# A change to a kernel

A Trainium2 kernel in raw Bass. Each change is traced through the code before it is run; then its result is given, and at the end why.

## The inputs

From the reference program:

~~~python
kernel_name = 'mk_flamingo_gated_d1_seqx_r4_48e99e'
~~~

The reference program's inputs, by name, type and shape:

~~~text
x: float32 [4, 1024, 256]
ctx_1024: float32 [4, 77, 256]
_lenS2: int32 [4]
g_xattn: float32 [1]
g_ffn: float32 [1]
L0_xattn_W: float32 [256, 256]
L0_xattn_b: float32 [256]
L0_ffn_router_w: float32 [8, 256]
L0_ffn_w_gate: float32 [8, 512, 256]
L0_ffn_w_up: float32 [8, 512, 256]
L0_ffn_w_down: float32 [8, 256, 512]
~~~

## The kernel

This version passes the check below.

~~~python
import concourse.bass as bass
from concourse import mybir
from contextlib import ExitStack
F32 = mybir.dt.float32
F32R = mybir.dt.float32r
BF16 = mybir.dt.bfloat16
I32 = mybir.dt.int32
U32 = mybir.dt.uint32
ALU = mybir.AluOpType
ACT = mybir.ActivationFunctionType
AX = mybir.AxisListType
P = 128
BATCH, SEQ, D = 4, 1024, 256
CTX = 77
NE, HID, TOPK = 8, 512, 2
N = BATCH * SEQ
DC, HC = D // P, HID // P
G = 4
GROUPS = N // (G * P)
HALF = GROUPS // 2
NT = N // P
QT = SEQ // P
KR = 96
OW = D + NE
EPS = 1e-5
MASKED = -float(2 ** 100)
REGION = N + P
TILES = (TOPK * N - NE) // P + NE
SPARE = TILES - TOPK * N // P
ROW = D + 1 + NE
TOK, CW = D, D + 1
XR = 4
TURNS = (TILES - 2) // XR
DOWN = 2 * HID
HALVES, HW = DC, DOWN + HC // DC * D
PIECE = HALVES * HW // XR
EARLY = 6
def moe_flamingo(nc, x, xT, ctx_rows, ctxT, lens, g_x, g_f, w_rows, wT, b_row, b_col, router, weights, out):
    sorted_rows = nc.dram_tensor("sorted_rows", (NE * REGION + SPARE * P, ROW), F32, kind="Internal").ap()
    es = ExitStack()
    with es:
        def sb(name, shape, dt=F32, stack=es):
            return stack.enter_context(nc.sbuf_tensor(name, shape, dt))
        def pb(name, shape, stack):
            return stack.enter_context(nc.psum_tensor(name, shape, F32))
        def sem(name):
            return es.enter_context(nc.semaphore(name))
        ident = sb("ident", [P, P])
        gates = sb("gates", [P, 2])
        tile_expert = sb("tile_expert", [1, TILES], I32)
        tile_row = sb("tile_row", [1, TILES], I32)
        pad_row = sb("pad_row", [1, NE], I32)
        skewed = sb("skewed", [1, 1], I32)
        pad_tile = sb("pad_tile", [P, ROW])
        lo = ExitStack()
        raw = [sb(f"raw{h}", [P, NE, HW], F32, lo) for h in range(HALVES)]
        lo.close()
        w_low = [sb(f"w_low{h}", [P, NE * HW], F32R) for h in range(HALVES)]
        w_high0 = sb("w_high0", [P, NE * HW], F32R)
        a = ExitStack()
        xg = sb("xg", [P, 2, G, D], F32, a)
        x2 = sb("x2", [P, 2, G, D], F32, a)
        xTg = sb("xTg", [P, 2, DC, G * P], F32, a)
        pay = sb("pay", [P, 2, G, ROW], F32, a)
        kr = sb("kr", [KR, BATCH, D], F32, a)
        krT = sb("krT", [P, BATCH, DC, KR], F32, a)
        ctxT_sb = sb("ctxT_sb", [P, DC, BATCH * CTX], F32, a)
        w_sb = sb("w_sb", [P, DC, D], F32, a)
        wT_sb = sb("wT_sb", [P, DC, OW], F32, a)
        brow = sb("brow", [1, OW], F32, a)
        bcol = sb("bcol", [P, DC], F32, a)
        ones_row = sb("ones_row", [1, CTX], F32, a)
        vw = sb("vw", [CTX, BATCH, OW], F32, a)
        kst = sb("kst", [KR, BATCH, 6], F32, a)
        kmv = sb("kmv", [KR, BATCH, 2], F32, a)
        lens_i = sb("lens_i", [P, BATCH], I32, a)
        lens_f = sb("lens_f", [P, BATCH], F32, a)
        graw = sb("graw", [P, 2], F32, a)
        kpos = sb("kpos", [P, CTX], F32, a)
        qpos = sb("qpos", [P, QT], F32, a)
        kmask = sb("kmask", [P, BATCH * CTX], F32, a)
        qmask = sb("qmask", [P, NT], F32, a)
        tri = sb("tri", [P, P], BF16, a)
        ones = sb("ones", [P, P], BF16, a)
        iota_e = sb("iota_e", [P, NE], F32, a)
        region = sb("region", [P, NE], F32, a)
        tok = sb("tok", [P, NT], I32, a)
        st1 = sb("st1", [P, G, 6], F32, a)
        mv1 = sb("mv1", [P, G, 2], F32, a)
        sm = sb("sm", [P, 2, G, CTX], F32, a)
        mx = sb("mx", [P, G], F32, a)
        ve = sb("ve", [P, 2, 2 * G], F32, a)
        lnv = sb("lnv", [P, 2 * G], F32, a)
        rt0 = sb("rt0", [P, 2 * G], F32, a)
        rt0sq = sb("rt0sq", [P, 2 * G], F32, a)
        rt0v = sb("rt0v", [P, 2 * G], F32, a)
        rt0c = sb("rt0c", [P, 2 * G], F32, a)
        rt = sb("rt", [P, 2, 2 * G], F32, a)
        nb = sb("nb", [P, 2, G], F32, a)
        sr = sb("sr", [P, 2, G, NE], F32, a)
        ex = sb("ex", [P, 2, G, CTX], F32, a)
        rs = sb("rs", [P, 2, G], F32, a)
        eT = sb("eT", [CTX, G * P], F32, a)
        rg = sb("rg", [P, G], F32, a)
        rgt = sb("rgt", [P, G], F32, a)
        lg0 = sb("lg0", [P, G, NE], F32, a)
        lg1 = sb("lg1", [P, G, NE], F32, a)
        lg = sb("lg", [P, G, NE], F32, a)
        st2 = sb("st2", [P, G, 6], F32, a)
        mv2 = sb("mv2", [P, G, 2], F32, a)
        rstd2 = sb("rstd2", [P, 2, G], F32, a)
        nmr2 = sb("nmr2", [P, 2, G], F32, a)
        m8 = sb("m8", [P, G, NE], F32, a)
        mi = sb("mi", [P, G, NE], U32, a)
        oh = sb("oh", [P, TOPK, G, NE], F32, a)
        picks = sb("picks", [P, G, NE], BF16, a)
        npicks = sb("npicks", [P, NE], F32, a)
        carry = sb("carry", [P, NE], BF16, a)
        dl = sb("dl", [P, G], F32, a)
        ed = sb("ed", [P, G], F32, a)
        ed1 = sb("ed1", [P, G], F32, a)
        rw = sb("rw", [P, G], F32, a)
        wk = sb("wk", [P, TOPK, G], F32, a)
        cw = sb("cw", [P, TOPK, G, NE], F32, a)
        place = sb("place", [P, G, NE], F32, a)
        po = sb("po", [P, TOPK, G, NE], F32, a)
        slot = sb("slot", [P, 2, TOPK, G], I32, a)
        need = sb("need", [1, NE], F32, a)
        start = sb("start", [1, NE], F32, a)
        skew_f = sb("skew_f", [1, 1], F32, a)
        soon = sb("soon", [1, NE], F32, a)
        J = sb("J", [1, TILES], F32, a)
        cnt = sb("cnt", [1, NE], F32, a)
        nti = sb("nti", [1, NE], I32, a)
        nts = sb("nts", [1, NE], I32, a)
        ntf = sb("ntf", [1, NE], F32, a)
        cum = sb("cum", [1, NE], F32, a)
        one8 = sb("one8", [1, NE], F32, a)
        past = sb("past", [1, TILES, NE], F32, a)
        pastn = sb("pastn", [1, TILES, NE], F32, a)
        tex = sb("tex", [1, TILES], F32, a)
        before = sb("before", [1, TILES], F32, a)
        rel = sb("rel", [1, TILES], F32, a)
        rel128 = sb("rel128", [1, TILES], F32, a)
        S = pb("S", [P, 2, 512], a)
        ET = pb("ET", [P, 512], a)
        R = pb("R", [P, 512], a)
        O = pb("O", [P, G, 512], a)
        a.close()
        w_high = [w_high0, sb("w_high1", [P, NE * HW], F32R)]
        xt = sb("xt", [P, XR, ROW])
        xtT = sb("xtT", [P, 2, 2, D], F32R)
        hid = sb("hid", [P, 2, HID])
        hT = sb("hT", [P, 2, HID], F32R)
        y = sb("y", [P, 2, D])
        XT = pb("XT", [P, 2, 512], es)
        GT = pb("GT", [P, 512], es)
        UP = pb("UP", [P, 512], es)
        HT = pb("HT", [P, 512], es)
        Y = pb("Y", [P, 2, 512], es)
        kr_zeroed = sem("kr_zeroed")
        small_loaded = sem("small_loaded")
        pool_consts = sem("pool_consts")
        pads_ready = sem("pads_ready")
        setup_steps = sem("setup_steps")
        keys_centred = sem("keys_centred")
        krT_ready = sem("krT_ready")
        krT_copied = sem("krT_copied")
        wr_ready = sem("wr_ready")
        wr_copied = sem("wr_copied")
        vw_ready = sem("vw_ready")
        vw_copied = sem("vw_copied")
        gates_ready = sem("gates_ready")
        raw_loaded = sem("raw_loaded")
        raw_late = sem("raw_late")
        dve_steps = sem("dve_steps")
        var_ready = sem("var_ready")
        ln_ready = sem("ln_ready")
        rsqrt_ready = sem("rsqrt_ready")
        scores_ready = sem("scores_ready")
        scores_free = sem("scores_free")
        negmax_ready = sem("negmax_ready")
        exp_ready = sem("exp_ready")
        expT_ready = sem("expT_ready")
        expT_copied = sem("expT_copied")
        attn_ready = sem("attn_ready")
        attn_used = sem("attn_used")
        bias2_ready = sem("bias2_ready")
        rows_normed = sem("rows_normed")
        gap_ready = sem("gap_ready")
        gap_exp_ready = sem("gap_exp_ready")
        picks_ready = sem("picks_ready")
        ranks_ready = sem("ranks_ready")
        slots_ready = sem("slots_ready")
        counts_ready = sem("counts_ready")
        table_steps = sem("table_steps")
        tables_ready = sem("tables_ready")
        pads_written = sem("pads_written")
        tileT_ready = sem("tileT_ready")
        tile_high = sem("tile_high")
        tile_low = sem("tile_low")
        gate_ready = sem("gate_ready")
        silu_ready = sem("silu_ready")
        up_ready = sem("up_ready")
        hidden_ready = sem("hidden_ready")
        hiddenT_ready = sem("hiddenT_ready")
        hidden_high = sem("hidden_high")
        hidden_low = sem("hidden_low")
        down_ready = sem("down_ready")
        y_ready = sem("y_ready")
        y_added = sem("y_added")
        weight_high = sem("weight_high")
        weight_low = sem("weight_low")
        passed_sp = sem("passed_sp")
        passed_pool = sem("passed_pool")
        passed_dve = sem("passed_dve")
        x_loaded = [sem(f"x_loaded{i}") for i in range(2)]
        xT_loaded = [sem(f"xT_loaded{i}") for i in range(2)]
        x2_stored = [sem(f"x2_stored{i}") for i in range(2)]
        scattered = [sem(f"scattered{i}") for i in range(2)]
        tile_loaded = [sem(f"tile_loaded{i}") for i in range(XR)]
        SCATTERED0 = 16 * TOPK * G
        X2_STORED0 = 16
        Y_READY0 = 2
        Y_ADDED0 = 16 * 2
        SMALL = 16 * (BATCH + 9)
        STEPS = 26
        def turns(eng, turn):
            with eng.Fori(0, HALF - 1) as i:
                turn(2 * i, 0, i, 2)
                turn(2 * i + 1, 1, i, 2)
            turn(GROUPS - 2, 0, HALF - 1, 1)
            turn(GROUPS - 1, 1, HALF - 1, 0)
        block = es.enter_context(nc.Block())
        @block.sync
        def _(sp):
            x_v = x.rearrange("(n p) d -> p n d", p=P)
            out_v = out[0:N, :].rearrange("(n p) d -> p n d", p=P)
            xT_v = xT.rearrange("(c p) n -> p c n", p=P)
            def load_x(g, r):
                sp.dma_start(xg[:, r], x_v[:, bass.ds(g * G, G), :]).then_inc(x_loaded[r], 16)
            def load_xT(g, r):
                sp.dma_start(xTg[:, r], xT_v[:, :, bass.ds(g * (G * P), G * P)]).then_inc(xT_loaded[r], 16)
            def load_weights(e, done):
                for h in range(HALVES):
                    sp.dma_start(raw[h][:, bass.ds(e, 1), :].rearrange("p e n -> p (e n)"),
                                 weights[bass.ds(e, 1), :, h].rearrange("e p n -> p (e n)")).then_inc(done, 16)
            def small(dst, src):
                sp.dma_start(dst, src).then_inc(small_loaded, 16)
            sp.sem_inc(x2_stored[0], X2_STORED0)
            sp.sem_inc(x2_stored[1], X2_STORED0)
            sp.wait_ge(kr_zeroed, 1)
            small(kr[0:CTX, :, :], ctx_rows.rearrange("b k d -> k b d"))
            for b in range(BATCH):
                small(kr[CTX:CTX + NE, b, :], router)
            small(graw[:, 0:1], g_x.to_broadcast([P, 1]))
            small(graw[:, 1:2], g_f.to_broadcast([P, 1]))
            small(lens_i[:], lens.to_broadcast([P, BATCH]))
            small(w_sb[:], w_rows.rearrange("(c p) d -> p c d", p=P))
            small(bcol[:], b_col)
            small(ctxT_sb[:], ctxT.rearrange("(c p) k -> p c k", p=P))
            small(wT_sb[:, :, 0:D], wT.rearrange("(c p) d -> p c d", p=P))
            small(brow[0:1, 0:D], b_row)
            for g in range(2):
                load_x(g, g)
                load_xT(g, g)
            def turn(k, r, i, behind):
                if behind > 1:
                    sp.wait_ge(scores_ready, k + 1)
                    load_xT(k + 2, r)
                sp.wait_ge(attn_used, k + 1)
                sp.dma_start(out_v[:, bass.ds(k * G, G), :], x2[:, r]).then_inc(x2_stored[r], 16)
                if behind > 1:
                    load_x(k + 2, r)
                    load_weights(k, raw_loaded)
            turns(sp, turn)
            for e in range(EARLY, NE):
                load_weights(e, raw_late)
            sp.wait_ge(tables_ready, 1)
            for e in range(NE):
                at = sp.value_load(pad_row[0:1, e:e + 1], min_val=0, max_val=NE * REGION - P)
                sp.dma_start(sorted_rows[bass.ds(at, P), :], pad_tile[:]).then_inc(pads_written, 16)
            sp.wait_ge(pads_written, 16 * NE)
            for r in range(2):
                sp.wait_ge(scattered[r], SCATTERED0 + 16 * TOPK * G * HALF)
                sp.wait_ge(x2_stored[r], 16 * HALF + X2_STORED0)
            sp.wait_ge(y_added, Y_ADDED0)
            def load_tile(j, s):
                at = sp.value_load(tile_row[0:1, bass.ds(j, 1)], min_val=0,
                                   max_val=NE * REGION + (SPARE - 1) * P)
                sp.dma_start(xt[:, s], sorted_rows[bass.ds(at, P), :]).then_inc(tile_loaded[s], 16)
            for s in range(XR):
                load_tile(s, s)
            with sp.Fori(1, TILES // XR) as i:
                for s in range(XR):
                    sp.wait_ge(y_added, 16 * (XR * i + s - XR + 1) + Y_ADDED0)
                    load_tile(XR * i + s, s)
            for j in range(TILES // XR * XR, TILES):
                sp.wait_ge(y_added, 16 * (j - XR + 1) + Y_ADDED0)
                load_tile(j, j % XR)
            sp.wait_ge(y_added, 16 * TILES + Y_ADDED0)
        @block.gpsimd
        def _(pool):
            nc.gpsimd.memset(ident[:], 1.0)
            nc.gpsimd.memset(tri[:], 1.0)
            nc.gpsimd.memset(ones[:], 1.0)
            nc.gpsimd.memset(pad_tile[:], 0.0)
            nc.gpsimd.memset(one8[:], 1.0).then_inc(pool_consts, 1)
            pool.wait_ge(pool_consts, 1)
            nc.gpsimd.affine_select(out=ident[:], in_=ident[:], pattern=[[-1, P]], compare_op=ALU.is_equal,
                                    fill=0.0, base=0, channel_multiplier=1)
            nc.gpsimd.affine_select(out=tri[:], in_=tri[:], pattern=[[1, P]], compare_op=ALU.is_gt,
                                    fill=0.0, base=0, channel_multiplier=-1)
            for ramp, step, count, by_partition in ((kpos, 1, CTX, 0), (qpos, P, QT, 1), (iota_e, 1, NE, 0),
                                                    (region, REGION, NE, 0), (J, 1, TILES, 0), (tok, P, NT, 1),
                                                    (need, XR, NE, 0)):
                nc.gpsimd.iota(ramp[:], [[step, count]], base=1 if ramp is need else 0,
                               channel_multiplier=by_partition,
                               allow_small_or_imprecise_dtypes=True).then_inc(pool_consts, 1)
            nc.gpsimd.iota(pad_tile[:, TOK:TOK + 1].bitcast(I32), [[1, 1]], base=N,
                           channel_multiplier=1).then_inc(pads_ready, 1)
            pool.wait_ge(pads_ready, 1)
            spare = sorted_rows[NE * REGION:, :].rearrange("(k p) c -> p k c", p=P)
            for r, tiles in enumerate(((0, SPARE // 2), (SPARE // 2, SPARE))):
                count = tiles[1] - tiles[0]
                nc.gpsimd.dma_start(spare[:, tiles[0]:tiles[1], :],
                                    pad_tile[:].unsqueeze(1).to_broadcast([P, count, ROW])
                                    ).then_inc(scattered[r], SCATTERED0)
            nc.gpsimd.dma_start(out[N:N + P, :], pad_tile[:, 0:D]).then_inc(y_added, Y_ADDED0)
            def turn(k, r, i, behind):
                pool.wait_ge(rows_normed, k + 1)
                pool.wait_ge(slots_ready, k + 1)
                pool.sem_inc(passed_pool)
                for t in range(G):
                    for e in range(TOPK):
                        nc.gpsimd.indirect_dma_start(
                            out=sorted_rows,
                            out_offset=bass.IndirectOffsetOnAxis(ap=slot[:, r, e, t:t + 1], axis=0),
                            in_=pay[:, r, t, :], in_offset=None).then_inc(scattered[r], 16)
            turns(pool, turn)
            def add(j, s):
                pool.wait_ge(y_ready, j + 1 + Y_READY0)
                pool.wait_ge(y_added, 16 * j + Y_ADDED0)
                pool.sem_inc(passed_pool)
                nc.gpsimd.indirect_dma_start(
                    out=out, out_offset=bass.IndirectOffsetOnAxis(ap=xt[:, s, TOK:TOK + 1].bitcast(I32), axis=0),
                    in_=y[:, s % 2, :], in_offset=None, compute_op=ALU.add).then_inc(y_added, 16)
            with pool.Fori(0, TILES // XR) as i:
                for s in range(XR):
                    add(XR * i + s, s)
            for j in range(TILES // XR * XR, TILES):
                add(j, j % XR)
        @block.scalar
        def _(act):
            act.sem_inc(y_ready, Y_READY0)
            act.wait_ge(small_loaded, SMALL)
            nc.scalar.activation(gates[:], graw[:], ACT.Tanh).then_inc(gates_ready, 1)
            nc.scalar.preload_act_table_set("natural_log_exp_and_others")
            for b in range(BATCH):
                act.wait_ge(krT_ready, b + 1)
                nc.scalar.copy(krT[:, b], O[:, b, 0:DC * KR].rearrange("p (c k) -> p c k", c=DC)).then_inc(krT_copied, 1)
            act.wait_ge(wr_ready, 1)
            nc.scalar.copy(brow[0:1, D:OW], R[0:1, 0:NE])
            nc.scalar.copy(wT_sb[:, :, D:OW], ET[:, 0:DC * NE].rearrange("p (c k) -> p c k", c=DC)).then_inc(wr_copied, 1)
            for b in range(BATCH):
                act.wait_ge(vw_ready, b + 1)
                nc.scalar.copy(vw[:, b], O[0:CTX, b, 0:OW]).then_inc(vw_copied, 1)
            def inverse_sqrt(k, r):
                act.wait_ge(var_ready, k + 2)
                nc.scalar.activation(lnv[:], ve[:, r], ACT.Ln).then_inc(ln_ready, 1)
                act.wait_ge(ln_ready, k + 2)
                nc.scalar.activation(rt0[:], lnv[:], ACT.Exp, scale=-0.5).then_inc(rsqrt_ready, 1)
            def exponentials(g, q):
                act.wait_ge(negmax_ready, g + 1)
                for t in range(G):
                    last = nc.scalar.activation(ex[:, q, t], sm[:, q, t], ACT.Exp, bias=nb[:, q, t:t + 1],
                                                scale=rt[:, 1 - q, t:t + 1], accum_out=rs[:, q, t:t + 1])
                last.then_inc(exp_ready, 1)
            def copy_expT(g):
                act.wait_ge(expT_ready, g + 1)
                nc.scalar.copy(eT[:], ET[0:CTX, :]).then_inc(expT_copied, 1)
            inverse_sqrt(-1, 1)
            exponentials(0, 0)
            copy_expT(0)
            def turn(k, r, i, behind):
                def norm(t):
                    return nc.scalar.activation(pay[:, r, t, 0:D], x2[:, r, t], ACT.Identity,
                                                bias=nmr2[:, r, t:t + 1], scale=rstd2[:, r, t:t + 1])
                inverse_sqrt(k, r)
                if behind > 0:
                    exponentials(k + 1, 1 - r)
                act.wait_ge(gap_ready, k + 1)
                nc.scalar.activation(ed[:], dl[:], ACT.Exp).then_inc(gap_exp_ready, 1)
                act.wait_ge(bias2_ready, k + 1)
                act.wait_ge(scattered[r], 16 * TOPK * G * i + SCATTERED0)
                norm(0)
                norm(1)
                if behind > 0:
                    copy_expT(k + 1)
                norm(2)
                norm(3)
                nc.scalar.copy(pay[:, r, :, TOK].bitcast(I32), tok[:, bass.ds(k * G, G)]).then_inc(rows_normed, 1)
            turns(act, turn)
            def cut_high(e, h, at, size):
                return nc.scalar.copy(w_high[h][:, bass.ds(e * HW + at, size)],
                                      raw[h][:, bass.ds(e, 1), at:at + size].rearrange("p e n -> p (e n)"))
            def cut_all_high(e):
                for h in range(HALVES):
                    last = cut_high(e, h, 0, HW)
                last.then_inc(weight_high, 1)
            act.wait_ge(raw_loaded, 16 * HALVES * EARLY)
            cut_all_high(0)
            def tile_highs(j, s):
                act.wait_ge(tileT_ready, j + 1)
                nc.scalar.copy(xtT[:, s % 2, 0], XT[:, s % 2, 0:D]).then_inc(tile_high, 1)
            def silu(j, s):
                act.wait_ge(gate_ready, j + 1)
                nc.scalar.activation(hid[:, s % 2], GT[:], ACT.Silu).then_inc(silu_ready, 1)
            def hidden_highs(j):
                act.wait_ge(hiddenT_ready, j + 1)
                nc.scalar.copy(hT[:, 0], HT[:]).then_inc(hidden_high, 1)
            def weigh(j, s, e):
                act.wait_ge(down_ready, j + 1)
                act.wait_ge(y_added, 16 * (j - 1) + Y_ADDED0)
                nc.scalar.mul(y[:, s % 2], Y[:, s % 2, 0:D], xt[:, s, bass.ds(e + CW, 1)]).then_inc(y_ready, 1)
            act.wait_ge(tables_ready, 1)
            is_skewed = act.value_load(skewed[:], min_val=0, max_val=1)
            with act.If(is_skewed == 1):
                act.wait_ge(raw_late, 16 * HALVES * (NE - EARLY))
                for e in range(1, NE):
                    cut_all_high(e)
            tile_highs(0, 0)
            tile_highs(1, 1)
            silu(0, 0)
            def turn(j, s, after=2, piece_of=None):
                e = act.value_load(tile_expert[0:1, bass.ds(j, 1)], min_val=0, max_val=NE - 1)
                if after > 0:
                    silu(j + 1, s + 1)
                hidden_highs(j)
                if after > 1:
                    tile_highs(j + 2, s + 2)
                if piece_of is not None:
                    with act.If(is_skewed == 0):
                        cut_high(piece_of, s * PIECE // HW, s * PIECE % HW, PIECE).then_inc(weight_high, 1)
                weigh(j, s, e)
            with act.Fori(0, EARLY - 1) as i:
                for s in range(XR):
                    turn(XR * i + s, s, piece_of=i + 1)
            act.wait_ge(raw_late, 16 * HALVES * (NE - EARLY))
            with act.Fori(EARLY - 1, NE - 1) as i:
                for s in range(XR):
                    turn(XR * i + s, s, piece_of=i + 1)
            with act.Fori(NE - 1, TURNS) as i:
                for s in range(XR):
                    turn(XR * i + s, s)
            for j in range(TURNS * XR, TILES):
                turn(j, j % XR, TILES - 1 - j)
        @block.vector
        def _(dve):
            tt, ts, stt = nc.vector.tensor_tensor, nc.vector.tensor_scalar, nc.vector.scalar_tensor_tensor
            def per_expert(v):
                return v.unsqueeze(2).to_broadcast([P, G, NE])
            def per_tile(v):
                return v.unsqueeze(1).to_broadcast([P, G, NE])
            nc.vector.memset(kr[:], 0.0).then_inc(kr_zeroed, 1)
            nc.vector.memset(carry[:], 0.0)
            nc.vector.memset(ve[:], 1.0)
            nc.vector.memset(ones_row[:], 1.0).then_inc(setup_steps, 1)
            dve.wait_ge(setup_steps, 1)
            dve.wait_ge(small_loaded, SMALL)
            for b in range(BATCH):
                last = nc.vector.bn_stats(kst[:, b], kr[:, b])
            last.then_inc(setup_steps, 1)
            dve.wait_ge(setup_steps, 2)
            for b in range(BATCH):
                last = nc.vector.bn_aggr(kmv[:, b], kst[:, b])
            last.then_inc(setup_steps, 1)
            dve.wait_ge(setup_steps, 3)
            for b in range(BATCH):
                ts(kr[:, b], kr[:, b], kmv[:, b, 0:1], None, ALU.subtract).then_inc(keys_centred, 1)
            nc.vector.tensor_copy(lens_f[:], lens_i[:]).then_inc(setup_steps, 1)
            dve.wait_ge(setup_steps, 4)
            dve.wait_ge(pool_consts, 8)
            for b in range(BATCH):
                ts(kmask[:, b * CTX:(b + 1) * CTX], kpos[:], lens_f[:, b:b + 1], MASKED, ALU.is_ge, ALU.mult)
                last = ts(qmask[:, b * QT:(b + 1) * QT], qpos[:], lens_f[:, b:b + 1], None, ALU.is_ge)
            last.then_inc(setup_steps, 1)
            dve.wait_ge(setup_steps, 5)
            dve.wait_ge(gates_ready, 1)
            base = [0, 0]
            def mark(ins):
                base[1] += 1
                ins.then_inc(dve_steps, 1)
                return base[1]
            def after(step):
                dve.wait_ge(dve_steps, base[0] + step)
            def statistics(st, source):
                for t in range(G):
                    last = nc.vector.bn_stats(st[:, t], source[:, t])
                return last
            def aggregates(mv, st):
                dve.sem_inc(passed_dve)
                for t in range(G):
                    last = nc.vector.bn_aggr(mv[:, t], st[:, t])
                return last
            def variances(out_, mv):
                return ts(out_, mv[:, :, 1], EPS, float(D), ALU.add, ALU.mult)
            def masked_scores(g, q, b):
                dve.wait_ge(scores_ready, g + 1)
                for t in range(G):
                    last = stt(out=sm[:, q, t], in0=kmask[:, bass.ds(b * CTX, CTX)],
                               scalar=qmask[:, bass.ds(g * G + t, 1)],
                               in1=S[:, q, t * KR:t * KR + CTX], op0=ALU.mult, op1=ALU.add)
                return last
            def router_part(q):
                nc.vector.tensor_copy(
                    sr[:, q], S[:, q, 0:G * KR].rearrange("p (t k) -> p t k", t=G)[:, :, CTX:CTX + NE]
                ).then_inc(scores_free, 1)
            def refine(k, r):
                dve.wait_ge(rsqrt_ready, k + 2)
                after(mark(tt(out=rt0sq[:], in0=rt0[:], in1=rt0[:], op=ALU.mult)))
                after(mark(tt(out=rt0v[:], in0=rt0sq[:], in1=ve[:, r], op=ALU.mult)))
                after(mark(ts(rt0c[:], rt0v[:], -0.5, 1.5, ALU.mult, ALU.add)))
                return mark(tt(out=rt[:, r], in0=rt0c[:], in1=rt0[:], op=ALU.mult))
            def negated_maxima(q):
                stt(out=nb[:, q], in0=mx[:], scalar=-1.0, in1=rt[:, 1 - q, 0:G],
                    op0=ALU.mult, op1=ALU.mult).then_inc(negmax_ready, 1)
            dve.wait_ge(x_loaded[0], 16)
            after(mark(statistics(st1, xg[:, 0])))
            after(mark(aggregates(mv1, st1)))
            variances(ve[:, 1, 0:G], mv1).then_inc(var_ready, 1)
            scores0 = mark(masked_scores(0, 0, 0))
            router_part(0)
            after(scores0)
            nc.vector.tensor_reduce(mx[:], sm[:, 0], axis=AX.X, op=ALU.max)
            after(refine(-1, 1))
            negated_maxima(0)
            base[0] = base[1]
            first = base[0]
            def turn(k, r, i, behind):
                base[0], base[1] = k * STEPS + first, 0
                q, b1 = 1 - r, i + r
                dve.wait_ge(exp_ready, k + 1)
                inv = mark(nc.vector.reciprocal(rg[:], rs[:, r]))
                if behind > 0:
                    dve.wait_ge(x_loaded[q], 16 * (i + r) + 16)
                    stats1 = mark(statistics(st1, xg[:, q]))
                after(inv)
                factor = mark(ts(rgt[:], rg[:], gates[:, 0:1], None, ALU.mult))
                if behind > 0:
                    after(stats1)
                    moments1 = mark(aggregates(mv1, st1))
                after(factor)
                dve.wait_ge(x2_stored[r], 16 * i + X2_STORED0)
                dve.wait_ge(attn_ready, k + 1)
                tt(out=lg0[:], in0=O[:, :, D:OW], in1=per_expert(rgt[:]), op=ALU.mult)
                for t in range(G):
                    last = stt(out=x2[:, r, t], in0=O[:, t, 0:D], scalar=rgt[:, t:t + 1], in1=xg[:, r, t],
                               op0=ALU.mult, op1=ALU.add)
                last.then_inc(attn_used, 1)
                if behind > 0:
                    after(moments1)
                    variances(ve[:, r, 0:G], mv1)
                dve.wait_ge(attn_used, k + 1)
                stats2 = mark(statistics(st2, x2[:, r]))
                sums = mark(tt(out=lg1[:], in0=lg0[:], in1=sr[:, r], op=ALU.add))
                after(stats2)
                moments2 = mark(aggregates(mv2, st2))
                after(moments2)
                variances(ve[:, r, G:2 * G], mv2).then_inc(var_ready, 1)
                if behind > 0:
                    scores = mark(masked_scores(k + 1, q, b1))
                    router_part(q)
                    after(scores)
                    nc.vector.tensor_reduce(mx[:], sm[:, q], axis=AX.X, op=ALU.max)
                after(refine(k, r))
                if behind > 0:
                    negated_maxima(q)
                root = mark(ts(rstd2[:, r], rt[:, r, G:2 * G], float(D) ** 0.5, None, ALU.mult))
                after(root)
                logits = mark(tt(out=lg[:], in0=lg1[:], in1=per_expert(rstd2[:, r]), op=ALU.mult))
                stt(out=nmr2[:, r], in0=mv2[:, :, 0], scalar=-1.0, in1=rstd2[:, r],
                    op0=ALU.mult, op1=ALU.mult).then_inc(bias2_ready, 1)
                after(logits)
                dve.sem_inc(passed_dve)
                for t in range(G):
                    last = nc.vector.max(m8[:, t], lg[:, t])
                largest = mark(last)
                after(largest)
                tt(out=dl[:], in0=m8[:, :, 1], in1=m8[:, :, 0], op=ALU.subtract).then_inc(gap_ready, 1)
                for t in range(G):
                    last = nc.vector.max_index(mi[:, t], m8[:, t], lg[:, t])
                after(mark(last))
                for e in range(TOPK):
                    last = tt(out=oh[:, e], in0=per_tile(iota_e[:]), in1=per_expert(mi[:, :, e]), op=ALU.is_equal)
                after(mark(last))
                tt(out=picks[:], in0=oh[:, 0], in1=oh[:, 1], op=ALU.add).then_inc(picks_ready, 1)
                dve.wait_ge(gap_exp_ready, k + 1)
                above = mark(ts(ed1[:], ed[:], 1.0, None, ALU.add))
                dve.wait_ge(ranks_ready, k + 1)
                places = mark(tt(out=place[:], in0=R[:, 0:G * NE].rearrange("p (t e) -> p t e", t=G),
                                 in1=per_tile(region[:]), op=ALU.add))
                after(above)
                share = mark(nc.vector.reciprocal(rw[:], ed1[:]))
                after(places)
                for e in range(TOPK):
                    last = tt(out=po[:, e], in0=oh[:, e], in1=place[:], op=ALU.mult)
                own = mark(last)
                after(share)
                first_w = mark(ts(wk[:, 0], rw[:], gates[:, 1:2], None, ALU.mult))
                after(own)
                dve.wait_ge(scattered[r], 16 * TOPK * G * i + SCATTERED0)
                with nc.allow_low_precision(reason="whole numbers below 2**24, summed in float32"):
                    nc.vector.tensor_reduce(slot[:, r], po[:], axis=AX.X, op=ALU.add)
                after(first_w)
                second_w = mark(tt(out=wk[:, 1], in0=wk[:, 0], in1=ed[:], op=ALU.mult))
                dve.wait_ge(picks_ready, k + 1)
                counted = mark(nc.vector.tensor_reduce(npicks[:], picks[:].rearrange("p t e -> p e t"),
                                                       axis=AX.X, op=ALU.add))
                after(second_w)
                for e in range(TOPK):
                    last = tt(out=cw[:, e], in0=oh[:, e], in1=per_expert(wk[:, e]), op=ALU.mult)
                weighed = mark(last)
                after(counted)
                carried = mark(tt(out=carry[:], in0=carry[:], in1=npicks[:], op=ALU.add))
                after(weighed)
                tt(out=pay[:, r, :, CW:ROW], in0=cw[:, 0], in1=cw[:, 1], op=ALU.add).then_inc(slots_ready, 1)
                if behind > 0:
                    assert base[1] == STEPS, base[1]
            turns(dve, turn)
            done = [0]
            def step(ins):
                done[0] += 1
                ins.then_inc(table_steps, 1)
                dve.wait_ge(table_steps, done[0])
            dve.wait_ge(counts_ready, 1)
            nc.vector.tensor_copy(cnt[:], R[0:1, 0:NE])
            step(ts(nti[:], R[0:1, 0:NE], float(P - 1), None, ALU.add))
            tt(out=pad_row[:], in0=region[0:1, :], in1=cnt[:], op=ALU.add)
            step(nc.vector.tensor_single_scalar(nts[:], nti[:], P.bit_length() - 1, ALU.logical_shift_right))
            step(nc.vector.tensor_copy(ntf[:], nts[:]))
            step(nc.vector.tensor_tensor_scan(cum[:], one8[:], ntf[:], 0.0, ALU.mult, ALU.add))
            tt(out=start[:], in0=cum[:], in1=ntf[:], op=ALU.subtract)
            step(tt(out=past[:], in0=J[:].unsqueeze(2).to_broadcast([1, TILES, NE]),
                    in1=cum[:].unsqueeze(1).to_broadcast([1, TILES, NE]), op=ALU.is_ge))
            tt(out=soon[:], in0=start[:], in1=need[:], op=ALU.is_lt)
            nc.vector.tensor_reduce(tex[:], past[:], axis=AX.X, op=ALU.add)
            step(tt(out=pastn[:], in0=past[:], in1=ntf[:].unsqueeze(1).to_broadcast([1, TILES, NE]), op=ALU.mult))
            nc.vector.tensor_reduce(skew_f[:], soon[0:1, 1:NE], axis=AX.X, op=ALU.max)
            step(nc.vector.tensor_reduce(before[:], pastn[:], axis=AX.X, op=ALU.add))
            nc.vector.tensor_copy(skewed[:], skew_f[:])
            step(tt(out=rel[:], in0=J[:], in1=before[:], op=ALU.subtract))
            step(ts(rel128[:], rel[:], float(P), None, ALU.mult))
            ts(tile_expert[:], tex[:], float(NE - 1), None, ALU.min)
            stt(out=tile_row[:], in0=tex[:], scalar=float(REGION), in1=rel128[:],
                op0=ALU.mult, op1=ALU.add).then_inc(tables_ready, 1)
            def cut_low(e, h, at, size):
                return tt(out=w_low[h][:, bass.ds(e * HW + at, size)],
                          in0=raw[h][:, bass.ds(e, 1), at:at + size].rearrange("p e n -> p (e n)"),
                          in1=w_high[h][:, bass.ds(e * HW + at, size)].bitcast(F32), op=ALU.subtract)
            def cut_all_low(e):
                dve.wait_ge(weight_high, e + 1)
                for h in range(HALVES):
                    last = cut_low(e, h, 0, HW)
                last.then_inc(weight_low, 1)
            cut_all_low(0)
            def tile_lows(j, s):
                dve.wait_ge(tile_high, j + 1)
                tt(out=xtT[:, s % 2, 1], in0=XT[:, s % 2, 0:D], in1=xtT[:, s % 2, 0].bitcast(F32),
                   op=ALU.subtract).then_inc(tile_low, 1)
            def gate_up(j, s):
                dve.wait_ge(silu_ready, j + 1)
                dve.wait_ge(up_ready, j + 1)
                tt(out=hid[:, s % 2], in0=hid[:, s % 2], in1=UP[:], op=ALU.mult).then_inc(hidden_ready, 1)
            def hidden_lows(j):
                dve.wait_ge(hidden_high, j + 1)
                tt(out=hT[:, 1], in0=HT[:], in1=hT[:, 0].bitcast(F32), op=ALU.subtract).then_inc(hidden_low, 1)
            is_skewed = dve.value_load(skewed[:], min_val=0, max_val=1)
            with dve.If(is_skewed == 1):
                for e in range(1, NE):
                    cut_all_low(e)
            tile_lows(0, 0)
            tile_lows(1, 1)
            gate_up(0, 0)
            def turn(j, s, after=2, piece_of=None):
                hidden_lows(j)
                if after > 0:
                    gate_up(j + 1, s + 1)
                if after > 1:
                    tile_lows(j + 2, s + 2)
                if piece_of is not None:
                    with dve.If(is_skewed == 0):
                        dve.wait_ge(weight_high, j + 2)
                        last = cut_low(piece_of, s * PIECE // HW, s * PIECE % HW, PIECE)
                        if s == XR - 1:
                            last.then_inc(weight_low, 1)
            with dve.Fori(0, NE - 1) as i:
                for s in range(XR):
                    turn(XR * i + s, s, piece_of=i + 1)
            with dve.Fori(NE - 1, TURNS) as i:
                for s in range(XR):
                    turn(XR * i + s, s)
            for j in range(TURNS * XR, TILES):
                turn(j, j % XR, TILES - 1 - j)
        @block.tensor
        def _(pe):
            mm = nc.tensor.matmul
            pe.wait_ge(pool_consts, 2)
            for b in range(BATCH):
                pe.wait_ge(keys_centred, b + 1)
                for c in range(DC):
                    last = nc.tensor.transpose(O[:, b, c * KR:(c + 1) * KR], kr[:, b, c * P:(c + 1) * P],
                                               ident[0:KR, 0:KR])
                last.then_inc(krT_ready, 1)
            pe.wait_ge(krT_copied, BATCH)
            def scores(g, r, b):
                for t in range(G):
                    for c in range(DC):
                        last = mm(S[:, r, t * KR:(t + 1) * KR], xTg[:, r, c, t * P:(t + 1) * P],
                                  krT[:, bass.ds(b, 1), c, :].rearrange("p b k -> p (b k)"),
                                  start=(c == 0), stop=(c == DC - 1))
                last.then_inc(scores_ready, 1)
            pe.wait_ge(small_loaded, SMALL)
            routerT = krT[:, 0, :, CTX:CTX + NE]
            for dc in range(DC):
                for c in range(DC):
                    mm(ET[:, dc * NE:(dc + 1) * NE], w_sb[:, c, dc * P:(dc + 1) * P], routerT[:, c],
                       start=(c == 0), stop=(c == DC - 1))
            for c in range(DC):
                last = mm(R[0:1, 0:NE], bcol[:, c:c + 1], routerT[:, c], start=(c == 0), stop=(c == DC - 1))
            last.then_inc(wr_ready, 1)
            for g in range(2):
                pe.wait_ge(xT_loaded[g], 16)
                scores(g, g, 0)
            pe.wait_ge(wr_copied, 1)
            for b in range(BATCH):
                for c in range(DC):
                    mm(O[0:CTX, b, 0:OW], ctxT_sb[:, c, b * CTX:(b + 1) * CTX], wT_sb[:, c], start=(c == 0), stop=False)
                mm(O[0:CTX, b, 0:OW], ones_row[:], brow[:], start=False, stop=True).then_inc(vw_ready, 1)
            pe.wait_ge(vw_copied, BATCH)
            def transpose_exp(g, r):
                pe.wait_ge(exp_ready, g + 1)
                for t in range(G):
                    last = nc.tensor.transpose(ET[0:CTX, t * P:(t + 1) * P], ex[:, r, t], ident[:])
                last.then_inc(expT_ready, 1)
            def attention(g, b):
                pe.wait_ge(expT_copied, g + 1)
                for t in range(G):
                    last = mm(O[:, t, 0:OW], eT[:, t * P:(t + 1) * P],
                              vw[:, bass.ds(b, 1), :].rearrange("p b k -> p (b k)"), start=True, stop=True)
                last.then_inc(attn_ready, 1)
            transpose_exp(0, 0)
            attention(0, 0)
            def turn(k, r, i, behind):
                if behind > 0:
                    pe.wait_ge(expT_copied, k + 1)
                    transpose_exp(k + 1, 1 - r)
                if behind > 1:
                    pe.wait_ge(xT_loaded[r], 16 * i + 32)
                    pe.wait_ge(scores_free, k + 1)
                    scores(k + 2, r, i + 1)
                pe.wait_ge(picks_ready, k + 1)
                ranks = R[:, 0:G * NE].rearrange("p (t e) -> p t e", t=G)
                mm(ranks, ones[:], carry[:].unsqueeze(1).to_broadcast([P, G, NE]), start=True, stop=False)
                for t in range(G - 1):
                    mm(ranks[:, t + 1:G], ones[:], picks[:, t:t + 1].to_broadcast([P, G - 1 - t, NE]),
                       start=False, stop=False, skip_group_check=True)
                mm(ranks, tri[:], picks[:], start=False, stop=True).then_inc(ranks_ready, 1)
                if behind > 0:
                    pe.wait_ge(attn_used, k + 1)
                    attention(k + 1, i + r)
            turns(pe, turn)
            pe.wait_ge(slots_ready, GROUPS)
            mm(R[:, 0:NE], ones[:], carry[:], start=True, stop=True).then_inc(counts_ready, 1)
            def expert(j):
                return pe.value_load(tile_expert[0:1, bass.ds(j, 1)], min_val=0, max_val=NE - 1)
            def transpose_tile(s):
                for c in range(DC):
                    last = nc.tensor.transpose(XT[:, s % 2, c * P:(c + 1) * P], xt[:, s % XR, c * P:(c + 1) * P], ident[:])
                last.then_inc(tileT_ready, 1)
            parts = (w_high, w_low)
            HI_LO = ((0, 0), (0, 1), (1, 0))
            def first_layer(bank, s, e, k):
                for c in range(DC):
                    for n, (px, pw) in enumerate(HI_LO):
                        last = mm(bank[:], xtT[:, s % 2, px, c * P:(c + 1) * P],
                                  parts[pw][c][:, bass.ds(e * HW + k * HID, HID)],
                                  start=(c == 0 and n == 0), stop=(c == DC - 1 and n == 2))
                return last
            def gate(j, s, e):
                pe.wait_ge(tile_low, j + 1)
                pe.wait_ge(weight_low, e + 1)
                if not isinstance(j, int) or j > 0:
                    pe.wait_ge(silu_ready, j)
                first_layer(GT, s, e, 0).then_inc(gate_ready, 1)
            def up(j, s, e):
                if not isinstance(j, int) or j > 0:
                    pe.wait_ge(hidden_ready, j)
                first_layer(UP, s, e, 1).then_inc(up_ready, 1)
            def transpose_hidden(j, s):
                pe.wait_ge(hidden_ready, j + 1)
                for c in range(HC):
                    last = nc.tensor.transpose(HT[:, c * P:(c + 1) * P], hid[:, s % 2, c * P:(c + 1) * P], ident[:])
                last.then_inc(hiddenT_ready, 1)
            def down(j, s, e):
                pe.wait_ge(y_ready, j - 1 + Y_READY0)
                pe.wait_ge(hidden_high, j + 1)
                for px in range(2):
                    if px == 1:
                        pe.wait_ge(hidden_low, j + 1)
                    for c in range(HC):
                        for pw in range(2 - px):
                            last = mm(Y[:, s % 2, 0:D], hT[:, px, c * P:(c + 1) * P],
                                      parts[pw][c // (HC // DC)][:, bass.ds(e * HW + DOWN + c % (HC // DC) * D, D)],
                                      start=(px == 0 and c == 0 and pw == 0), stop=(px == 1 and c == HC - 1))
                last.then_inc(down_ready, 1)
            def turn(j, s, turns, after=2):
                e, e1 = expert(j), expert(j + 1) if after > 0 else None
                if after > 0:
                    gate(j + 1, s + 1, e1)
                transpose_hidden(j, s)
                if after > 0:
                    up(j + 1, s + 1, e1)
                if after > 1:
                    pe.wait_ge(tile_loaded[(s + 2) % XR], 16 * (turns + 1 + (s + 2) // XR))
                    pe.wait_ge(tile_low, j + 1)
                    transpose_tile(s + 2)
                down(j, s, e)
            pe.wait_ge(tables_ready, 1)
            e0 = expert(0)
            for j in range(2):
                pe.wait_ge(tile_loaded[j], 16)
                transpose_tile(j)
            gate(0, 0, e0)
            up(0, 0, e0)
            with pe.Fori(0, TURNS) as i:
                for s in range(XR):
                    turn(XR * i + s, s, i)
            for j in range(TURNS * XR, TILES):
                turn(j, j % XR, TURNS, TILES - 1 - j)
def kernel(x, ctx_1024, _lenS2, g_xattn, g_ffn, L0_xattn_W, L0_xattn_b, L0_ffn_router_w, L0_ffn_w_gate,
           L0_ffn_w_up, L0_ffn_w_down):
    import numpy as np
    import concourse.bacc as bacc
    from concourse.bass_utils import run_bass_kernel_spmd
    rows = np.asarray(x).reshape(N, D)
    ctx = np.asarray(ctx_1024)
    W = np.asarray(L0_xattn_W)
    b = np.asarray(L0_xattn_b)
    def by_chunk(w):
        e, rows_, cols = w.shape
        return w.reshape(e, rows_ // P, P, cols).transpose(0, 2, 1, 3)
    gate, up, down = (by_chunk(np.asarray(w).transpose(0, 2, 1)) for w in (L0_ffn_w_gate, L0_ffn_w_up, L0_ffn_w_down))
    weights = np.concatenate([np.stack([gate, up], axis=3).reshape(NE, P, HALVES, DOWN),
                              down.reshape(NE, P, HALVES, HW - DOWN)], axis=3)
    laid_out = {
        "x": rows, "xT": rows.T,
        "ctx_rows": ctx, "ctxT": ctx.reshape(BATCH * CTX, D).T,
        "lens": np.asarray(_lenS2).reshape(1, BATCH),
        "g_x": np.asarray(g_xattn).reshape(1, 1), "g_f": np.asarray(g_ffn).reshape(1, 1),
        "w_rows": W, "wT": W.T, "b_row": b.reshape(1, D), "b_col": b.reshape(DC, P).T,
        "router": np.asarray(L0_ffn_router_w), "weights": weights,
    }
    nc = bacc.Bacc("TRN2", target_bir_lowering=False, num_devices=1, dynamic_dma_scratch_size=4096)
    arrays, args = {}, []
    for name, a in laid_out.items():
        a = np.ascontiguousarray(a)
        arrays[f"in_{name}"] = a
        args.append(nc.dram_tensor(f"in_{name}", a.shape, mybir.dt.from_np(a.dtype), kind="ExternalInput").ap())
    args.append(nc.dram_tensor("out_rows", (N + P, D), F32, kind="ExternalOutput").ap())
    moe_flamingo(nc, *args)
    r = run_bass_kernel_spmd(nc, [arrays], core_ids=[0])
    return r.results[0]["out_rows"][:N].reshape(BATCH, SEQ, D)
~~~

## The check

Each version is built for the chip and then run in the instruction-level simulator with its race detector on. The run must end, and the outputs must be finite and agree with the reference within bounds. A version can fail by a data race, a semaphore race, a deadlock, NaN or inf, wrong values, a read of memory that it has not written, or a refusal by the build. The simulator fills memory that was never written with NaN and refuses most reads of bytes that still belong to an earlier tile. The race detector takes semaphore waits and drains, with what follows from them, as order. Queue order serves between TensorE's matmuls and transposes, except in the row-tile case below; on another engine it does not order a compute instruction's write after an earlier compute instruction's read, whatever the distance. It also counts as data races, when nothing orders them, two engines on one PSUM bank and 32-partition quadrant, reads included; two matmuls from different row tiles of one tiling mode into one bank and quadrant; and two Pool instructions in which different Q7 cores both read or both write the same 16 partitions, the cores being counted from each operand's start partition. A wait on an engine's compute instruction covers its earlier compute instructions. Most reads of SBUF or PSUM bytes last written under another tensor's name are refused, padding included.

## Change 1, to the kernel above

~~~diff
--- before.py
+++ after.py
@@ -314,7 +314,7 @@
             for ramp, step, count, by_partition in ((kpos, 1, CTX, 0), (qpos, P, QT, 1), (iota_e, 1, NE, 0),
                                                     (region, REGION, NE, 0), (J, 1, TILES, 0), (tok, P, NT, 1),
                                                     (need, XR, NE, 0)):
-                nc.gpsimd.iota(ramp[:], [[step, count]], base=1 if ramp is need else 0,
+                nc.gpsimd.iota(ramp[:], [[step, count]], base=2 if ramp is need else 0,
                                channel_multiplier=by_partition,
                                allow_small_or_imprecise_dtypes=True).then_inc(pool_consts, 1)
             nc.gpsimd.iota(pad_tile[:, TOK:TOK + 1].bitcast(I32), [[1, 1]], base=N,
@@ -669,7 +669,6 @@
                 tt(out=xtT[:, s % 2, 1], in0=XT[:, s % 2, 0:D], in1=xtT[:, s % 2, 0].bitcast(F32),
                    op=ALU.subtract).then_inc(tile_low, 1)
             def gate_up(j, s):
-                dve.wait_ge(silu_ready, j + 1)
                 dve.wait_ge(up_ready, j + 1)
                 tt(out=hid[:, s % 2], in0=hid[:, s % 2], in1=UP[:], op=ALU.mult).then_inc(hidden_ready, 1)
             def hidden_lows(j):
@@ -681,6 +680,7 @@
                     cut_all_low(e)
             tile_lows(0, 0)
             tile_lows(1, 1)
+            dve.wait_ge(silu_ready, 1)
             gate_up(0, 0)
             def turn(j, s, after=2, piece_of=None):
                 hidden_lows(j)
@@ -789,13 +789,8 @@
                 return last
             def gate(j, s, e):
                 pe.wait_ge(tile_low, j + 1)
-                pe.wait_ge(weight_low, e + 1)
-                if not isinstance(j, int) or j > 0:
-                    pe.wait_ge(silu_ready, j)
                 first_layer(GT, s, e, 0).then_inc(gate_ready, 1)
             def up(j, s, e):
-                if not isinstance(j, int) or j > 0:
-                    pe.wait_ge(hidden_ready, j)
                 first_layer(UP, s, e, 1).then_inc(up_ready, 1)
             def transpose_hidden(j, s):
                 pe.wait_ge(hidden_ready, j + 1)
@@ -803,19 +798,15 @@
                     last = nc.tensor.transpose(HT[:, c * P:(c + 1) * P], hid[:, s % 2, c * P:(c + 1) * P], ident[:])
                 last.then_inc(hiddenT_ready, 1)
             def down(j, s, e):
-                pe.wait_ge(y_ready, j - 1 + Y_READY0)
-                pe.wait_ge(hidden_high, j + 1)
+                pe.wait_ge(hidden_low, j + 1)
                 for px in range(2):
-                    if px == 1:
-                        pe.wait_ge(hidden_low, j + 1)
                     for c in range(HC):
                         for pw in range(2 - px):
                             last = mm(Y[:, s % 2, 0:D], hT[:, px, c * P:(c + 1) * P],
                                       parts[pw][c // (HC // DC)][:, bass.ds(e * HW + DOWN + c % (HC // DC) * D, D)],
                                       start=(px == 0 and c == 0 and pw == 0), stop=(px == 1 and c == HC - 1))
                 last.then_inc(down_ready, 1)
-            def turn(j, s, turns, after=2):
-                e, e1 = expert(j), expert(j + 1) if after > 0 else None
+            def turn(j, s, turns, e, e1, after=2):
                 if after > 0:
                     gate(j + 1, s + 1, e1)
                 transpose_hidden(j, s)
@@ -823,9 +814,10 @@
                     up(j + 1, s + 1, e1)
                 if after > 1:
                     pe.wait_ge(tile_loaded[(s + 2) % XR], 16 * (turns + 1 + (s + 2) // XR))
-                    pe.wait_ge(tile_low, j + 1)
                     transpose_tile(s + 2)
+                e2 = expert(j + 2) if after > 1 else None
                 down(j, s, e)
+                return e1, e2
             pe.wait_ge(tables_ready, 1)
             e0 = expert(0)
             for j in range(2):
@@ -834,10 +826,12 @@
             gate(0, 0, e0)
             up(0, 0, e0)
             with pe.Fori(0, TURNS) as i:
+                e, e1 = expert(XR * i), expert(XR * i + 1)
                 for s in range(XR):
-                    turn(XR * i + s, s, i)
+                    e, e1 = turn(XR * i + s, s, i, e, e1)
+            e, e1 = expert(TURNS * XR), expert(TURNS * XR + 1)
             for j in range(TURNS * XR, TILES):
-                turn(j, j % XR, TURNS, TILES - 1 - j)
+                e, e1 = turn(j, j % XR, TURNS, e, e1, TILES - 1 - j)
 def kernel(x, ctx_1024, _lenS2, g_xattn, g_ffn, L0_xattn_W, L0_xattn_b, L0_ffn_router_w, L0_ffn_w_gate,
            L0_ffn_w_up, L0_ffn_w_down):
     import numpy as np
~~~

### Trace

1. The hunks, in order.
 - Pool `iota`: base of `need` goes from 1 to 2, so `need[e]` becomes 4e+2 (it feeds `soon`, `skew_f`, `skewed`).
 - DVE `gate_up`: the wait on `silu_ready` is dropped. It touches `hid` and bank `UP`.
 - DVE prologue: one `dve.wait_ge(silu_ready, 1)` is put before `gate_up(0, 0)`.
 - PE `gate`: the waits on `weight_low` and `silu_ready` go. It touches `w_high`, `w_low` and bank `GT`.
 - PE `up`: the `hidden_ready` wait goes. It touches bank `UP`.
 - PE `down`: the waits on `y_ready` and `hidden_high` go, and `hidden_low` moves in front. It touches the `Y` banks and `hT`.
 - PE `turn`: the expert numbers are passed in, `tile_low` before `transpose_tile` goes, and `expert(j + 2)` is read before `down`.
 - PE loops: `e, e1` are loaded at the head of each trip and again before the tail.

2. `need` and the lost `weight_low` wait. Are expert e's weights cut before `gate(t)` reads them? The pieces of expert e are cut in DVE turns 4(e-1) to 4e-1. DVE turn j runs `hidden_lows(j)`, `gate_up(j+1)`, `tile_lows(j+2)` and then the cut. `tile_lows(t)` therefore sits in turn t-2, after the cuts of turns up to t-3. `gate(t)` waits `tile_low >= t+1`, so it needs t-3 >= 4e-1, that is t >= 4e+2. In the unskewed case `start[e] >= need[e] = 4e+2` for e = 1..7; for e = 1 the first tile is at least 6, and `tile_lows(6)` in turn 4 follows the cuts of turns 0..3. In the skewed case `cut_all_low` for all experts precedes `tile_lows(0)`. Expert 0 is cut before it as well. Spare tiles use expert 7 and lie at or after `start[7]`. `w_high` is covered because each `cut_low` comes after DVE's `wait_ge(weight_high, j + 2)`. This closes; base 2 fits the new ordering exactly.

3. `gate_up` without its own `silu_ready` wait. Does DVE still see `hid` written by `silu(j+1)`? DVE runs `hidden_lows(j)` first, with `dve.wait_ge(hidden_high, j + 1)`. ACT turn j issues `silu(j + 1, s + 1)` before `hidden_highs(j)`. A wait on `hidden_high` j+1 covers that silu. For j+1 = 0 the new `dve.wait_ge(silu_ready, 1)` stands in. For the last, `gate_up(70)` in turn 69 follows `hidden_high >= 70`, after `silu(70)`. Closed.

4. `gate` without `silu_ready`. `gate(t)` overwrites the single bank `GT`, whose previous contents are read by ACT in `silu(t-1)`. Is that read ordered before the write by the remaining wait, `tile_low >= t+1`?
 - Middle trip, t = 10: `tile_lows(10)` waits `tile_high >= 11`. ACT turn 8 issues `silu(9)`, `hidden_highs(8)`, `tile_highs(10)`. The chain covers `silu(9)`.
 - t = 2: `tile_highs(2)` is in ACT turn 0, after `silu(1)`. Covered.
 - Last, t = 70: `tile_highs(70)` is in turn 68, after `silu(69)`. Covered.
 - t = 1: `tile_highs(1, 1)` is in the ACT prologue, whose order is `tile_highs(0, 0)`, `tile_highs(1, 1)`, `silu(0, 0)`. The `silu(0)` comes after the instruction that brings `tile_high` to 2. DVE also raises `tile_low` to 2 in `tile_lows(1, 1)`, before its new `dve.wait_ge(silu_ready, 1)`. So `tile_low >= 2` says nothing of `silu(0)`.

5. Is there some other path to `gate(1)`? PE in order: `tables_ready`, `tile_loaded[0]`, `tile_loaded[1]`, two `transpose_tile`, `gate(0)` waiting `tile_low >= 1`, `up(0)`, then at trip 0 the two `value_load`s and `gate(1, 1, e1)` waiting `tile_low >= 2`. The first wait on anything behind `silu(0)` is `hidden_ready >= 1` in `transpose_hidden(0)`, which stands after `gate(1)`. `silu(0)` itself waits `gate_ready >= 1`, so it can only start when `gate(0)` ends, and PE may go on through `up(0)` into `gate(1)`. What holds `gate(1)` back from `silu(0)` is only time, such as that of the six matmuls of `up(0)`, which is not an order. The old line `pe.wait_ge(silu_ready, j)` with j = 1 was what held it. Hence ACT's read of `GT[:]` in `nc.scalar.activation(hid[:, 0], GT[:], ACT.Silu)` and PE's write of `GT` in `gate(1)` are unordered. They share one bank and all four quadrants. The Trainium skill, in its PSUM page, says that two engines on one bank and quadrant are not arbitrated and that the access must be guarded by a semaphore.

6. `up` without `hidden_ready`. `up(j+1)` overwrites `UP`, read by `gate_up(j)`. In PE turn j, `transpose_hidden(j)` runs before it and waits `hidden_ready >= j+1`, which is `gate_up(j)`. For `up(1)` this is `hidden_ready >= 1`. `up(0)` has no earlier reader of that tile bank in this phase; the attention reads of aliased PSUM lie before `tables_ready` and the scattered rows. Closed.

7. `down` without `y_ready`. `down(j)` writes `Y[:, j % 2]`, last read by `weigh(j-2)` on ACT. It waits `hidden_low >= j+1`; `hidden_lows(j)` waits `hidden_high >= j+1`; ACT's `hidden_highs(j)` in turn j follows `weigh(j-1)` in turn j-1. Covered with one turn to spare. `hidden_high` follows from the same chain, so `hT[:, 0]` is written as well as `hT[:, 1]`.

8. `transpose_tile(s + 2)` without `tile_low >= j+1`. It overwrites `XT[:, j % 2]`, read by `tile_highs(j)` and `tile_lows(j)`. `gate(j+1)` in the same PE turn has already waited `tile_low >= j+2`. Closed. The `tile_loaded` wait is unchanged.

9. Expert numbers. TILES is 71 and TURNS is 17. Trip i loads `expert(4i)` and `expert(4i+1)`; s = 0..3 read 4i+2..4i+5, at most 69. The tail loads 68 and 69; turn 68 loads 70, turn 69 passes `None`, and turn 70 has `after` 0 and uses neither `gate` nor `up`. Each `e` matches its tile. Nothing waits on `weight_low` any more; its increments alone do no harm. No cycle arises, since waits are removed, and for the one moved in front in `down`, `hidden_low(j)` needs only `hiddenT_ready`, issued earlier in the PE turn.

10. Weighing. All places close except the first handover of `GT`. The steady-state argument holds from tile 2 on, but the ACT prologue places `silu(0)` after `tile_highs(1)`, so `gate(1)` has no order after `silu(0)`. The missing order is there on every schedule, and it lies at the start of the expert phase, before any output could be compared. The forecast is a data race on bank `GT` between ACT and PE.

Verdict before the run: it fails with a data race (chance of passing: 4 in 100).

### Result

The version failed with a data race.

~~~text
PsumBankConflict: PSUM bank conflict (core 0): Activation READ(GT) and the earlier PE WRITE(GT) both use PSUM bank 2, partitions 0-31, and nothing orders them: the earlier instruction is PE instruction #217 and engine Activation is only synchronized with PE instructions through #205.
Prior Instruction I-2742 :  PE Matmult out=[dt.float32@GT_set:[[512, 128], [1, 512]]] in=[dt.float32r@w_high1_set:R[PE_tmp_2736][[12288, 128], [1, 512]], dt.float32r@xtT_set+896:[[1024, 128], [1, 128]]] start_tensor_calc=False stop_tensor_calc=True tile_size=(128, 128) tile_position=(0, 0)  update:S[gate_ready]++1
Current Instruction I-906 : ACT Activation wait:S[gate_ready]>=1 out=[dt.float32@hid_set:[[1024, 128], [1, 512]]] in=[dt.float32@GT_set:[[512, 128], [1, 512]], 0, 1, 0] func=ActivationFunctionType.Silu  update:S[silu_ready]++1
~~~

## Trying a fix

Steps 4 and 5 found this. PE #217 is the last matmul of `gate(1)`, after the six of `up(0)`; Activation is `silu(0)`, synchronized only through #205, the end of `gate(0)`. PE must wait for `silu_ready` 1 once, before the loop; later tiles are already ordered.

~~~diff
--- before.py
+++ after.py
@@ -826,4 +826,5 @@
             gate(0, 0, e0)
             up(0, 0, e0)
+            pe.wait_ge(silu_ready, 1)
             with pe.Fori(0, TURNS) as i:
                 e, e1 = expert(XR * i), expert(XR * i + 1)
~~~

The wait puts `silu(0)` before `gate(1)`; from tile 2 on `tile_low` carries the order. No cycle arises, since `silu(0)` needs only `gate(0)`, already issued. `silu(1)` needs `gate(1)`, so its increment follows the new wait and the counted increment. Other removed waits appear covered by `hidden_low`, `tile_low` and `hidden_ready`. The remaining risk is a fault later in the expert phase that this stop hid. Chance of passing: 92 in 100.

The patched version passed the check.

The run confirms that this one wait ends the race and that no second fault shows in the simulator; the patched version was not run on a chip. It cures the fault and keeps the other removals, giving up overlap of `gate(1)` with `silu(0)`. "PE must wait" is too strong: `silu(0, 0)` before `tile_highs(1, 1)` would serve. "needs only `gate(0)`" is false: ACT's queue puts `tile_highs(1, 1)`, hence `tileT_ready`, first. PE issues those transposes before the new wait, so the finding of no cycle stands. The list of covering waits leaves out `hidden_high`, which covers the wait dropped in `gate_up`.

## Why change 1 failed

The rule is in the Trainium skill's PSUM page and in the check: two engines on one bank and quadrant need a semaphore order, since the hardware does not arbitrate. Before the change, `pe.wait_ge(silu_ready, j)` in `gate` gave it for every tile but the first. A chip could raise `PSUM_COLLISION` or give `silu(0)` wrong data; whether timing hides it is not run.

The trace in hindsight. The forecast was right, and steps 4 and 5 decided it. Step 9 is false where it says "`hidden_low(j)` needs only `hiddenT_ready`": `hidden_lows(j)` waits `hidden_high >= j+1`, and ACT reaches `hidden_highs(j)` only behind `silu(j+1)`, where there is one, which needs `gate_ready >= j+2`, and behind `weigh(j-1)`, which needs `down_ready >= j`. Those PE instructions are issued earlier too, so its finding of no cycle stands. Step 5 also lists PE's prologue out of order: each `tile_loaded[j]` wait stands directly before its own `transpose_tile(j)`, which changes nothing in the argument. In step 2, "each `cut_low`" is too wide: the wait for `j + 2` stands before the pieces, while `cut_all_low` waits `weight_high >= e + 1`, which covers `w_high` there. The patched version keeps the other removals, so the simulator accepts together the orders argued in steps 3, 6, 7 and 8, and those of step 2 for the side of `is_skewed` that its inputs take; no run tested one of these hunks alone.

To carry over. When a semaphore wait is dropped because another wait implies it in steady state, redo the implication for the prologue and the tail, where the engines' issue order can differ from that of the loop body.
